# A change to a kernel

A Trainium2 kernel in raw Bass. Each change is traced through the code before it is run; then its result is given, and at the end why.

## The inputs

From the reference program:

~~~python
kernel_name = 'mk_conv_seq_d2_conv_nchw512_r2_0c22c0'
~~~

The reference program's inputs, by name, type and shape:

~~~text
x: float32 [4, 256, 32, 32]
L0_conv_Wb: float32 [256, 256]
L0_conv_Wc: float32 [256, 256]
L0_conv_Wd: float32 [256, 256]
L0_conv_gamma: float32 [1]
L1_conv_gamma: float32 [256]
L1_conv_beta: float32 [256]
L1_conv_wq: float32 [256, 256]
L1_conv_bq: float32 [256]
L1_conv_wk: float32 [256, 256]
L1_conv_bk: float32 [256]
L1_conv_wv: float32 [256, 256]
L1_conv_bv: float32 [256]
L1_conv_wp: float32 [256, 256]
L1_conv_bp: float32 [256]
~~~

## The kernel

This version passes the check below. Parts that the changes do not touch are left out, as marked.

~~~python
from contextlib import ExitStack
import concourse.bass as bass
from concourse import mybir
F32 = mybir.dt.float32
F32R = mybir.dt.float32r
ALU = mybir.AluOpType
ACT = mybir.ActivationFunctionType
AX_X = mybir.AxisListType.X
P = 128
IMAGES = 4
C = 256
KT = C // P
N = 1024
H = 512
NT = N // P
HEADS = 4
HD = C // HEADS
PAIRS = HEADS // 2
GROUP = C // 32
EPS = 1e-5
QSCALE = HD ** -0.5
T0_IMAGE = NT
T1_IMAGE = HEADS * NT
T1_BASE = IMAGES * T0_IMAGE
LAG = 2
FIRST_A = ["a0", "a1", "a2", "a3"]
D_STEPS = [1, 2, 4, 5]
# ... lines 28 to 33 left out
def ends(parts):
    return [g if isinstance(g, str) else g[0] for g in parts if isinstance(g, str) or g[1] == g[2] - 1]
D_GROUPS = ["d0", "d1", "d2", "d3"]
# ... lines 37 to 46 left out
GN_STEP = 13
AV_PARTS = 4
# ... lines 49 to 54 left out
PAIR_ENDS = ["prev_av7", "av1", "av3", "av5"]
WARM_UP = (10, 8)
SUM_BEHIND, PAIR_BEHIND = 1, 2
DVE_TILES = 1
EPILOGUE_AV, EPILOGUE_OUT = ["left_av", "right_av"], ["left_out", "right_out"]
SIDE = H // 2
NORM_STEPS0 = [3, 4, 5, 6]
NORM_STEPS1 = [5, 9, 13, 17]
X_HALVES = 2
def of_image(parts, first=False, last=False):
    def has(name):
        return not ((first and name.startswith("prev_")) or (last and name.startswith("next_"))
                    or (not first and name.startswith("first_")))
    return [g for g in parts if has(g if isinstance(g, str) else g[0])]
STRETCHES = {"first_a": (FIRST_A, 1), "layer0": (PARTS0, IMAGES - 1), "layer0_last": (PARTS0_LAST, 1),
# ... lines 70 to 89 left out
PLACES, BASES = place_groups()
class Plan:
    def __init__(self, stretch, repeat=0):
        self.names = ends(STRETCHES[stretch][0])
        self.places = PLACES[stretch]
        self.base = BASES[stretch] + len(self.names) * repeat
        self.first, self.last = stretch == "layer1_first", stretch == "layer1_last"
    def has(self, name):
        return name in self.names
    def number(self, name):
        return self.base + self.names.index(name)
    def bank(self, name):
        return self.places[name][0]
    def before(self, name):
        return self.base + self.places[name][1]
    def until(self, name, kinds):
        return sum(n.removeprefix("prev_").removeprefix("next_").removeprefix("first_").startswith(kinds)
                   for n in self.names[:self.names.index(name) + 1])
def plan0(i, last=False):
    return Plan("layer0_last") if last else Plan("layer0", i)
def plan1(i):
    if isinstance(i, int) and i == 0:
        return Plan("layer1_first")
    if isinstance(i, int) and i == IMAGES - 1:
        return Plan("layer1_last")
    return Plan("layer1", i - 1)
EXP_CREDIT = 2
TRANS_CREDIT = 4
SPLIT_CREDIT = 2
GROUP_CREDIT = 6
EVAC_CREDIT = 2
FREE_CREDIT = 1
BQ, BK, BV, BP, GNW, GNB, GAMMA = 0, 2, 4, 6, 8, 10, 12
NVEC = 13
GN_SETS = [(0, IMAGES - 1), (IMAGES - 1, IMAGES)]
WEIGHTS = ["b", "c", "d", "q", "k", "v", "p"]
LATER_WEIGHTS = WEIGHTS[2:]
def products(his, los):
    (ah, bh), (al, bl) = his, los
    return [(ah, bh), (al, bh), (ah, bl)]
def build(nc, x, weights, vecs, out):
    y_dram = nc.dram_tensor("y_scratch", (IMAGES, KT, P, N), F32, kind="Internal").ap()
    ctx = ExitStack()
    with ctx:
        def sb(name, shape, dt=F32, scope=ctx):
            return scope.enter_context(nc.sbuf_tensor(name, shape, dt))
        def sem(name):
            return ctx.enter_context(nc.semaphore(name))
        vec = sb("vec", [P, NVEC])
# ... lines 139 to 154 left out
        w_hi = {w: sb(f"w{w}_hi", [P, KT, C], F32R) for w in "dqkvp"}
        w_lo = {w: sb(f"w{w}_lo", [P, KT, C], F32R) for w in "dqkvp"}
        start = ExitStack()
        w_raw = {w: sb(f"w{w}_raw", [P, KT, C], F32, start) for w in "bc"}
        w_later = sb("w_later", [P, len(LATER_WEIGHTS), KT, C], F32, start)
        w_raw.update({w: w_later[:, n, :, :] for n, w in enumerate(LATER_WEIGHTS)})
        bc_hi = {w: sb(f"w{w}_hi", [P, KT, C], F32R, start) for w in "bc"}
        bc_lo = {w: sb(f"w{w}_lo", [P, KT, C], F32R, start) for w in "bc"}
# ... lines 163 to 179 left out
        sb("unused", [P, 3 * N], F32, layer0)
        d_hi = sb("d_hi", [P, NT, C], F32R, layer0)
        d_lo = sb("d_lo", [P, NT, C], F32R, layer0)
        y_out = sb("y_out", [P, 4, H], F32, layer0)
        layer0.close()
        q_st = sb("q_st", [P, HEADS, N], F32R)
        k_st = sb("k_st", [P, 2, HEADS, N], F32R)
        qk = sb("qk", [P, 2, 2, H], F32R)
        v_st = sb("v_st", [P, NT, HEADS, 2, HD], F32R)
        o_sum = sb("o_sum", [P, 2, H])
        o_hi = sb("o_hi", [P, KT, H], F32R)
        o_lo = sb("o_lo", [P, KT, H], F32R)
        y_res = sb("y_res", [P, 2, H])
        scores = ctx.enter_context(nc.psum_tensor("scores", [P, 2, N], F32))
        trans = ctx.enter_context(nc.psum_tensor("trans", [P, 2, H], F32))
        acc = ctx.enter_context(nc.psum_tensor("acc", [P, 2, H], F32))
        consts_ready = sem("consts_ready")
        vec_loaded = sem("vec_loaded")
        w_loaded = sem("w_loaded")
        later_loaded = sem("later_loaded")
        w_high = sem("w_high")
        w_split = sem("w_split")
        x_loaded = [sem("x_loaded0"), sem("x_loaded1")]
        x_high = sem("x_high")
        x_split = sem("x_split")
        res_loaded = sem("res_loaded")
        y_ready = sem("y_ready")
        y_stored = sem("y_stored")
        scores_ready = sem("scores_ready")
        max_ready = sem("max_ready")
        exp_ready = sem("exp_ready")
        rsum_ready = sem("rsum_ready")
        prob_ready = sem("prob_ready")
        last_prob_ready = sem("last_prob_ready")
        transposed = sem("transposed")
        pt_high = sem("pt_high")
        pt_split = sem("pt_split")
        acc_done = sem("acc_done")
        acc_high = sem("acc_high")
        acc_evac = sem("acc_evac")
        gn_chain = sem("gn_chain")
        gn_var_ready = sem("gn_var_ready")
        gn_root_ready = sem("gn_root_ready")
# ... lines 223 to 236 left out
        out_stored = sem("out_stored")
        pool_steps = sem("pool_steps")
        plan_first_a, plan_epilogue = Plan("first_a"), Plan("epilogue")
        CHUNK_DMA = 4 * 16
        QK_IMAGE = 4 * CHUNK_DMA
        def head_outputs(step):
            return [name for name in ends(step) if "av" in name]
        def other_groups(step):
            return [name for name in ends(step) if "av" not in name]
        def h_difference(engine, c):
            k, half = c // 2, c % 2
            cols = slice(half * H, (half + 1) * H)
            engine.tensor_tensor(h_lo[:, k, cols], y_in[:, k, half, :], h_hi[:, k, cols].bitcast(F32),
                                 ALU.subtract).then_inc(h_split, 1)
        def pair_difference(engine, pair):
            engine.tensor_tensor(o_lo[:, pair, :], o_sum[:, pair, :], o_hi[:, pair, :].bitcast(F32),
                                 ALU.subtract).then_inc(o_split, 1)
        def flat(ap):
            return ap.rearrange("p a b -> p (a b)")
        def pt_block(buf, half_slot, t, h):
            return buf[:, half_slot, 4 * h:4 * h + 4, (t % 4) * P:(t % 4 + 1) * P]
        def d_part(buf, n):
            return buf[:, 2 * n:2 * n + 2, :].rearrange("p a b -> p (a b)")
        def qk_bias(r):
            return vec[:, BK + r // 4:BK + r // 4 + 1] if r % 4 >= 2 else bq8[:, r // 4:r // 4 + 1]
        block = ctx.enter_context(nc.Block())
        @block.sync
        def _(sp):
            for s in (y_stored, out_stored, *qk_stacked):
                sp.sem_inc(s, FREE_CREDIT)
            for w in "bc":
                sp.dma_start(w_raw[w][:, :, :], weights[w].rearrange("(k p) c -> p k c", p=P)).then_inc(w_loaded, 16)
            def load_x(i):
                for half in range(X_HALVES):
                    cols = slice(half * H, (half + 1) * H)
                    sp.dma_start(x_raw[:, :, cols], x[i, :, :, cols].rearrange("k p n -> p k n")).then_inc(x_loaded[half], 16)
            load_x(0)
            sp.dma_start(vec[:, :], vecs).then_inc(vec_loaded, 16)
            sp.dma_start(w_later[:, :, :, :].rearrange("p w k c -> p (w k) c"),
                         weights["later"].rearrange("w p c -> p w c")).then_inc(later_loaded, 16)
            def evacuated(plan, name):
                sp.wait_ge(acc_evac, EVAC_CREDIT + plan.number(name) + 1)
            def restack(plan, name):
                r = int(name[-1])
# ... lines 281 to 283 left out
                for n in range(2):
                    head, rows = 2 * pair + n, slice(n * HD, (n + 1) * HD)
                    for u in range(2):
                        if is_k:
                            dst, src = k_st[u * HD:(u + 1) * HD, :, head, cols], qk[rows, slot, :, :]
                        else:
                            dst, src = q_st[u * HD:(u + 1) * HD, head, cols], qk[rows, slot, u, :]
                        sp.dma_start(dst.bitcast(F32), src.bitcast(F32)).then_inc(qk_stacked[slot], 16)
            def load_y(i):
                sp.dma_start(y_in[:, :, :, :], y_dram[i].rearrange("k p (a n) -> p k a n", a=2)).then_inc(y_loaded, 16)
            def image0(i, last):
                plan = plan0(i, last)
                sp.wait_ge(y_stored, FREE_CREDIT + i * 64)
                for a in range(4):
                    sp.dma_start(y_out[:, a, :], x[i, a % 2, :, (a // 2) * H:(a // 2 + 1) * H]).then_inc(res_loaded, 16)
                if last:
                    load_y(0)
                else:
                    sp.wait_ge(x_split, X_HALVES * (i + 1))
                    load_x(i + 1)
                for name in plan.names:
                    if name.startswith("next_qk"):
                        restack(plan, name)
                    elif name.startswith("av"):
                        a = int(name[-1])
                        sp.wait_ge(y_ready, 4 * i + a + 1)
                        sp.dma_start(y_dram[i, a % 2, :, (a // 2) * H:(a // 2 + 1) * H], y_out[:, a, :])\
                            .then_inc(y_stored, 16)
# ... lines 312 to 314 left out
            def load_residual(i, half):
                sp.wait_ge(out_stored, FREE_CREDIT + 64 * i + 32 * half)
                for o in range(2):
                    sp.dma_start(y_res[:, o, :], y_dram[i, o, :, half * H:(half + 1) * H]).then_inc(yres_loaded, 16)
            def store(plan, name, i):
                n = int(name[-1])
                evacuated(plan, name)
                sp.dma_start(out[i, n % 2, :, (n // 2) * H:(n // 2 + 1) * H], y_res[:, n % 2, :]).then_inc(out_stored, 16)
            def image1(i):
                plan = plan1(i)
                if plan.first:
                    restack(plan, "first_qk6")
                    sp.wait_ge(y_stored, FREE_CREDIT + IMAGES * 64)
                restack(plan, "qk7")
                if not plan.last:
                    sp.wait_ge(h_split, 4 * i + 4)
                    load_y(i + 1)
                if not plan.first:
                    store(plan, "prev_out2", i - 1)
                    store(plan, "prev_out3", i - 1)
                load_residual(i, 0)
                for name in plan.names:
                    if name.startswith("next_qk"):
                        restack(plan, name)
                    elif name.startswith("out"):
                        store(plan, name, i)
                load_residual(i, 1)
            image1(0)
            with sp.Fori(1, IMAGES - 1) as i:
                image1(i)
            image1(IMAGES - 1)
            for side, name in enumerate(EPILOGUE_OUT):
                cols = slice(side * SIDE, (side + 1) * SIDE)
                evacuated(plan_epilogue, name)
                sp.dma_start(out[IMAGES - 1, :, :, H:2 * H][:, :, cols].rearrange("k p n -> p k n"),
                             y_res[:, :, cols]).then_inc(out_stored, 16)
            sp.wait_ge(out_stored, FREE_CREDIT + IMAGES * 64)
        @block.gpsimd
        def _(pool):
            pool.sem_inc(o_split, FREE_CREDIT)
            nc.gpsimd.memset(ident[:, :], 0.0).then_inc(consts_ready, 1)
            nc.gpsimd.memset(gavg[:, :], 1.0 / GROUP).then_inc(consts_ready, 1)
            pool.wait_ge(consts_ready, 2)
            nc.gpsimd.affine_select(out=ident[:, :], in_=ident[:, :], compare_op=ALU.not_equal, fill=1.0,
                                    base=0, pattern=[[-1, P]], channel_multiplier=1).then_inc(consts_ready, 1)
            groups = gavg[:, :].rearrange("p (g c) -> p g c", c=GROUP)
            nc.gpsimd.affine_select(out=groups, in_=groups, compare_op=ALU.is_ge, fill=0.0, base=0,
                                    pattern=[[-GROUP, P // GROUP], [0, GROUP]], channel_multiplier=1).then_inc(consts_ready, 1)
            nc.gpsimd.memset(minus_half[:, :, :], -0.5).then_inc(consts_ready, 1)
            pool.wait_ge(consts_ready, 5)
            nc.gpsimd.affine_select(out=groups, in_=groups, compare_op=ALU.is_ge, fill=0.0, base=GROUP - 1,
                                    pattern=[[GROUP, P // GROUP], [0, GROUP]], channel_multiplier=-1).then_inc(consts_ready, 1)
            def wait_scalar(semaphore, value):
                pool.wait_ge(semaphore, value)
                pool.sem_inc(pool_steps, 1)
            def normalise(t0, t):
                wait_scalar(rsum_ready, t0 + t + 1)
                p = prob[:, t % 2, :]
                nc.gpsimd.tensor_scalar(p, p, rsum[:, t % 2:t % 2 + 1], 1.0, ALU.mult, ALU.mult)\
                    .then_inc(prob_ready, 1)
            def norm_chunk(n, c):
                k, half = c // 2, c % 2
                if c == 0:
                    wait_scalar(y_loaded, 16 * n + 16)
                    wait_scalar(gn_affine, n + 1)
                y = y_in[:, k, half, :]
                nc.gpsimd.tensor_scalar(y, y, gn_now[:, k:k + 1], gn_now[:, KT + k:KT + k + 1],
                                        ALU.mult, ALU.add).then_inc(h_full, 1)
            def norm_chunk_low(n, c):
                pool.wait_ge(h_high, 4 * n + c + 1)
                h_difference(nc.gpsimd, c)
            def norm_squares(n):
                images = slice(*GN_SETS[n])
                pool.wait_ge(gn_dev_ready, n + 1)
                nc.gpsimd.tensor_tensor(gn_sqdev[:, images, :], gn_dev[:, images, :], gn_dev[:, images, :],
                                        ALU.mult).then_inc(gn_squared, 1)
            def norm_root(n):
                images = slice(*GN_SETS[n])
                pool.wait_ge(gn_var_ready, n + 1)
                nc.gpsimd.tensor_tensor(gn_root[:, images, :], gn_var[:, images, :], minus_half[:, images, :],
                                        ALU.pow).then_inc(gn_root_ready, 1)
            def norm_step(n, s):
                if s - 2 in NORM_STEPS1:
                    norm_chunk_low(n, NORM_STEPS1.index(s - 2))
                if s in NORM_STEPS1:
                    norm_chunk(n, NORM_STEPS1.index(s))
# ... lines 401 to 412 left out
            def pair_low(i, j):
                pool.wait_ge(o_high, 4 * i + j // 2 + 1)
                pair_difference(nc.gpsimd, (j // 2) % 2)
            def pairs_of(i, names):
                for name in names:
                    if name in PAIR_ENDS:
                        pair_low(i - 1 if name == "prev_av7" else i, int(name[-1]))
            def image1(i):
                plan = plan1(i)
                for s in range(T1_IMAGE):
                    if s + 1 < T1_IMAGE - DVE_TILES or not plan.last:
                        normalise(T1_BASE + T1_IMAGE * i, s + 1)
                    if plan.first and s == GN_STEP + SUM_BEHIND:
                        norm_squares(1)
                    if plan.first and s == 17:
                        norm_root(1)
                    if not plan.last:
                        norm_step(i + 1, s)
                    if s >= PAIR_BEHIND:
                        pairs_of(i, [name for name in head_outputs(STEPS1[s - PAIR_BEHIND]) if plan.has(name)])
# ... lines 433 to 437 left out
        def _(act):
            act.sem_inc(exp_ready, EXP_CREDIT)
            def wait_acc(number):
                act.wait_ge(acc_done, GROUP_CREDIT + number + 1)
            def exp(t0, t):
                act.wait_ge(max_ready, t0 + t + 1)
                act.wait_ge(transposed, TRANS_CREDIT + 2 * (t0 + t) - 2)
                nc.scalar.activation(prob[:, t % 2, :], scores[:, t % 2, :], ACT.Exp,
                                     bias=negmax[:, t % 2:t % 2 + 1], scale=1.0,
                                     accum_out=rowsum[:, t % 2:t % 2 + 1]).then_inc(exp_ready, 1)
            def trans_high(t0, t, av_before):
                if t % 4 == 0 and av_before is not None:
                    wait_acc(av_before)
                for h in range(2):
                    act.wait_ge(transposed, TRANS_CREDIT + 2 * (t0 + t) + h + 1)
                    nc.scalar.activation(pt_block(pt_hi, (t // 4) % 2, t, h),
                                         trans[:, h, :].rearrange("p (j n) -> p j n", n=P),
                                         ACT.Copy).then_inc(pt_high, 1)
            def weight_high(w):
                nc.scalar.activation(flat(w_hi[w]), flat(w_raw[w]), ACT.Copy,
                                     scale=QSCALE if w == "q" else 1.0).then_inc(w_high, 1)
            def x_part_high(i, half):
                act.wait_ge(x_loaded[half], 16 * i + 16)
                cols = slice(half * H, (half + 1) * H)
                nc.scalar.activation(x_hi[:, :, cols], x_raw[:, :, cols], ACT.Copy).then_inc(x_high, 1)
            def high(dst, plan, name):
                wait_acc(plan.number(name))
                nc.scalar.activation(dst, acc[:, plan.bank(name), :], ACT.Copy).then_inc(acc_high, 1)
            def a_high(plan, name):
                a = int(name[-1])
                high(a_hi[:, a % 2, (a // 2) * H:(a // 2 + 1) * H], plan, name)
            act.wait_ge(w_loaded, 2 * 16)
            weight_high("b")
            weight_high("c")
            for ct in range(KT):
                wait_acc(ct)
                nc.scalar.activation(wk_hi[:, ct, :], acc[:, ct, 0:C], ACT.Copy).then_inc(acc_high, 1)
            x_part_high(0, 0)
            x_part_high(0, 1)
            act.wait_ge(later_loaded, 16)
            for name, w in zip(FIRST_A, LATER_WEIGHTS):
                a_high(plan_first_a, name)
                weight_high(w)
            weight_high(LATER_WEIGHTS[-1])
            def chunk_high(plan, name, i):
                r = int(name[-1])
                act.wait_ge(qk_stacked[r % 2], FREE_CREDIT + QK_IMAGE * i + CHUNK_DMA * (r // 2))
                wait_acc(plan.number(name))
                nc.scalar.activation(qk[:, r % 2, 0, :], acc[:, plan.bank(name), :], ACT.Identity,
                                     bias=qk_bias(r), scale=1.0).then_inc(acc_high, 1)
            def norm_chunk_high(n, c):
                k, half = c // 2, c % 2
                act.wait_ge(h_full, 4 * n + c + 1)
                nc.scalar.activation(h_hi[:, k, half * H:(half + 1) * H], y_in[:, k, half, :], ACT.Copy)\
                    .then_inc(h_high, 1)
            def image0(i, last):
                plan, t0 = plan0(i, last), T0_IMAGE * i
                def trans(t):
                    before = BASES["layer0"] + len(LAYER0) * (i - 1) + LAYER0.index("av3" if t >= 4 else "av1")
                    trans_high(t0, t, before)
# ... lines 498 to 522 left out
            def values_high(plan, name):
                v = int(name[-1])
                wait_acc(plan.number(name))
                for j in range(2):
                    ins = nc.scalar.activation(
                        v_st[:, 2 * v + j, :, 0, :],
                        acc[:, plan.bank(name), j * C:(j + 1) * C].rearrange("p (h d) -> p h d", d=HD), ACT.Copy)
                ins.then_inc(acc_high, 1)
            def output_rows(plan, name, i):
                j = int(name[-1])
                pair = (j // 2) % 2
                rows = slice((j % 2) * HD, (j % 2 + 1) * HD)
                wait_acc(plan.number(name))
                if j % 2 == 0:
                    act.wait_ge(o_split, FREE_CREDIT + 4 * i + max(j // 2 - 1, 0))
                nc.scalar.activation(o_sum[rows, pair, :], acc[HD:2 * HD, plan.bank(name), :], ACT.Identity,
                                     bias=vec[rows, BV + pair:BV + pair + 1], scale=1.0).then_inc(o_part, 1)
            def pair_high(plan, name, i):
                pair = (int(name[-1]) // 2) % 2
                act.wait_ge(acc_evac, EVAC_CREDIT + plan.number(name) + 1)
                nc.scalar.activation(o_hi[:, pair, :], o_sum[:, pair, :], ACT.Copy).then_inc(o_high, 1)
            def pairs_of(plan, step, i):
                for name in ends(step):
                    if plan.has(name) and name in PAIR_ENDS:
                        pair_high(plan, name, i - 1 if name == "prev_av7" else i)
# ... lines 548 to 562 left out
            def image1(i):
                plan, t1 = plan1(i), T1_BASE + T1_IMAGE * i
                for s in range(T1_IMAGE):
                    j = s // 4
                    if j >= 2:
                        before = plan.number(f"av{j - 2}")
                    elif plan.first:
                        before = None
                    elif j == 1:
                        before = plan.number("prev_av7")
                    else:
                        before = plan.base - (LAYER1[::-1].index("av6") + 1)
                    if s >= SUM_BEHIND:
                        evacuate(plan, head_outputs(STEPS1[s - SUM_BEHIND]), i)
                    if s >= PAIR_BEHIND:
                        pairs_of(plan, STEPS1[s - PAIR_BEHIND], i)
                    if plan.last and s == T1_IMAGE - 1:
                        evacuate(plan, head_outputs(STEPS1[s]), i)
                    trans_high(t1, s, before)
                    if s + LAG < T1_IMAGE or not plan.last:
                        exp(t1, s + LAG)
                    if not plan.last and s - 1 in NORM_STEPS1:
                        norm_chunk_high(i + 1, NORM_STEPS1.index(s - 1))
                    evacuate(plan, other_groups(STEPS1[s]), i)
                if not plan.last:
                    evacuate(plan, head_outputs(STEPS1[T1_IMAGE - 1]), i)
# ... lines 589 to 592 left out
            for side, name in enumerate(EPILOGUE_AV):
                cols = slice(side * SIDE, (side + 1) * SIDE)
                wait_acc(plan_epilogue.number(name))
                nc.scalar.activation(o_sum[HD:2 * HD, 1, cols], acc[HD:2 * HD, plan_epilogue.bank(name), 0:SIDE],
                                     ACT.Identity, bias=vec[HD:2 * HD, BV + 1:BV + 2], scale=1.0).then_inc(o_part, 1)
                act.wait_ge(acc_evac, EVAC_CREDIT + plan_epilogue.number(name) + 1)
                nc.scalar.activation(o_hi[:, 1, cols], o_sum[:, 1, cols], ACT.Copy).then_inc(o_high, 1)
        @block.vector
        def _(dve):
            dve.sem_inc(acc_evac, EVAC_CREDIT)
            dve.sem_inc(pt_split, SPLIT_CREDIT)
            def row_max(t0, t):
                dve.wait_ge(scores_ready, t0 + t + 1)
                nc.vector.tensor_reduce(negmax[:, t % 2:t % 2 + 1], scores[:, t % 2, :], AX_X, ALU.max,
                                        negate=True).then_inc(max_ready, 1)
            def recip(t0, t):
                dve.wait_ge(exp_ready, EXP_CREDIT + t0 + t + 1)
                nc.vector.reciprocal(rsum[:, t % 2:t % 2 + 1], rowsum[:, t % 2:t % 2 + 1]).then_inc(rsum_ready, 1)
            def normalise_last(t0, t):
                dve.wait_ge(rsum_ready, t0 + t + 1)
                p = prob[:, t % 2, :]
                nc.vector.tensor_scalar(p, p, rsum[:, t % 2:t % 2 + 1], 1.0, ALU.mult, ALU.mult)\
                    .then_inc(last_prob_ready, 1)
            def trans_low(t0, t):
                for h in range(2):
                    dve.wait_ge(pt_high, 2 * (t0 + t) + h + 1)
                    slot = (t // 4) % 2
                    nc.vector.tensor_tensor(pt_block(pt_lo, slot, t, h),
                                            trans[:, h, :].rearrange("p (j n) -> p j n", n=P),
                                            pt_block(pt_hi, slot, t, h).bitcast(F32),
                                            ALU.subtract).then_inc(pt_split, 1)
            def wait_acc(number):
                dve.wait_ge(acc_done, GROUP_CREDIT + number + 1)
            links = [0]
            def link(instructions):
                for ins in instructions:
                    ins.then_inc(gn_chain, 1)
                links[0] += len(instructions)
                dve.wait_ge(gn_chain, links[0])
            def norm_channels(n):
                first, end = GN_SETS[n]
                for m in range(KT * first, KT * end):
                    nc.vector.bn_aggr(gn_mv[:, m // KT, m % KT, :], y_stats[:, m * 12:(m + 1) * 12])\
                        .then_inc(gn_stats, 1)
            def norm_deviations(n, plan, name="gn0"):
                images = slice(*GN_SETS[n])
                size = GN_SETS[n][1] - GN_SETS[n][0]
                avg = acc[:, plan.bank(name), 0:size * KT * 2].rearrange("p (i k v) -> p i k v", k=KT, v=2)
                wait_acc(plan.number(name))
                nc.vector.tensor_copy(gn_mean[:, images, :], avg[:, :, :, 0]).then_inc(gn_chain, 1)
                links[0] += 1
                nc.vector.tensor_copy(gn_var[:, images, :], avg[:, :, :, 1]).then_inc(acc_evac, 1)
                dve.wait_ge(gn_chain, links[0])
                nc.vector.tensor_tensor(gn_dev[:, images, :], gn_mv[:, images, :, 0], gn_mean[:, images, :],
                                        ALU.subtract).then_inc(gn_dev_ready, 1)
            def norm_variance(n, plan, name="gn1"):
                images = slice(*GN_SETS[n])
                size = GN_SETS[n][1] - GN_SETS[n][0]
                dev = acc[:, plan.bank(name), 0:size * KT].rearrange("p (i k) -> p i k", k=KT)
                wait_acc(plan.number(name))
                dve.wait_ge(acc_evac, EVAC_CREDIT + plan.number(name.replace("1", "0")) + 1)
                nc.vector.scalar_tensor_tensor(gn_var[:, images, :], dev, EPS, gn_var[:, images, :],
                                               ALU.add, ALU.add).then_inc(acc_evac, 1)
                dve.wait_ge(acc_evac, EVAC_CREDIT + plan.number(name) + 1)
                dve.sem_inc(gn_var_ready, 1)
            def norm_affine(n):
# ... lines 659 to 665 left out
                link([nc.vector.tensor_tensor(gn_scale[:, m, KT:2 * KT], vec[:, GNB:GNB + KT],
                                              gn_scale[:, m, KT:2 * KT], ALU.subtract) for m in images])
            def norm_low(c):
                dve.wait_ge(h_high, c + 1)
                h_difference(nc.vector, c)
            def norm_next(m):
                nc.vector.tensor_copy(gn_now[:, :], gn_scale[:, m, :]).then_inc(gn_affine, 1)
            def weight_low(w):
                dve.wait_ge(w_high, WEIGHTS.index(w) + 1)
                nc.vector.scalar_tensor_tensor(flat(w_lo[w]), flat(w_raw[w]), QSCALE if w == "q" else 1.0,
                                               flat(w_hi[w]).bitcast(F32), ALU.mult, ALU.subtract).then_inc(w_split, 1)
            def x_part_low(i, half):
                dve.wait_ge(x_high, X_HALVES * i + half + 1)
                cols = slice(half * H, (half + 1) * H)
                nc.vector.tensor_tensor(x_lo[:, :, cols], x_raw[:, :, cols], x_hi[:, :, cols].bitcast(F32),
                                        ALU.subtract).then_inc(x_split, 1)
            def low(lo, hi, plan, name, highs):
                dve.wait_ge(acc_high, highs)
                nc.vector.tensor_tensor(lo, acc[:, plan.bank(name), :], hi.bitcast(F32),
                                        ALU.subtract).then_inc(acc_evac, 1)
            def a_low(plan, name, highs):
                a = int(name[-1])
                cols = slice((a // 2) * H, (a // 2 + 1) * H)
                low(a_lo[:, a % 2, cols], a_hi[:, a % 2, cols], plan, name, highs)
            weight_low("b")
            weight_low("c")
            for ct in range(KT):
                dve.wait_ge(acc_high, ct + 1)
                nc.vector.tensor_tensor(wk_lo[:, ct, :], acc[:, ct, 0:C], wk_hi[:, ct, :].bitcast(F32),
                                        ALU.subtract).then_inc(acc_evac, 1)
            x_part_low(0, 0)
            x_part_low(0, 1)
            for n, (name, w) in enumerate(zip(FIRST_A, LATER_WEIGHTS)):
                a_low(plan_first_a, name, KT + n + 1)
                weight_low(w)
            weight_low(LATER_WEIGHTS[-1])
            dve.wait_ge(vec_loaded, 16)
            nc.vector.tensor_scalar(bq8[:, :], vec[:, BQ:BQ + 2], QSCALE, None, ALU.mult).then_inc(w_split, 1)
            HIGH0 = KT + len(FIRST_A)
            KINDS0, KINDS1 = ("d", "a0", "a1", "a2", "a3", "qk"), ("v", "qk")
            HIGH_IMAGE0 = plan0(0).until(LAYER0[-1], KINDS0)
            HIGH_LAYER0 = HIGH0 + HIGH_IMAGE0 * (IMAGES - 1) + plan0(IMAGES - 1, True).until("next_qk5", KINDS0)
            HIGH_IMAGE1 = plan1(1).until(plan1(1).names[-1], KINDS1)
            def chunk_low(plan, name, highs):
                r = int(name[-1])
                dve.wait_ge(acc_high, highs)
                nc.vector.scalar_tensor_tensor(qk[:, r % 2, 1, :], acc[:, plan.bank(name), :], qk_bias(r),
                                               qk[:, r % 2, 0, :].bitcast(F32),
                                               ALU.add, ALU.subtract).then_inc(acc_evac, 1)
            def image0(i, last):
                plan, t0 = plan0(i, last), T0_IMAGE * i
                highs = HIGH0 + HIGH_IMAGE0 * i
                def result(a):
                    if a == 0:
                        dve.wait_ge(res_loaded, 64 * i + 64)
                    wait_acc(plan.number(f"av{a}"))
                    nc.vector.scalar_tensor_tensor(y_out[:, a, :], acc[:, plan.bank(f"av{a}"), :],
                                                   vec[:, GAMMA:GAMMA + 1], y_out[:, a, :],
                                                   ALU.mult, ALU.add).then_inc(acc_evac, 1)
                    dve.wait_ge(acc_evac, EVAC_CREDIT + plan.number(f"av{a}") + 1)
                    col = ((i * KT + a % 2) * 2 + a // 2) * 6
                    nc.vector.bn_stats(y_stats[:, bass.ds(col, 6)], y_out[:, a, :]).then_inc(y_ready, 1)
                if last:
                    dve.wait_ge(y_ready, 4 * (IMAGES - 1))
# ... lines 730 to 773 left out
            def values_low(plan, name, highs):
                v = int(name[-1])
                dve.wait_ge(acc_high, highs)
                for j in range(2):
                    ins = nc.vector.tensor_tensor(
                        v_st[:, 2 * v + j, :, 1, :],
                        acc[:, plan.bank(name), j * C:(j + 1) * C].rearrange("p (h d) -> p h d", d=HD),
                        v_st[:, 2 * v + j, :, 0, :].bitcast(F32), ALU.subtract)
                ins.then_inc(acc_evac, 1)
            def output_add(plan, name, i):
                j = int(name[-1])
                pair = (j // 2) % 2
                rows = slice((j % 2) * HD, (j % 2 + 1) * HD)
                dve.wait_ge(o_part, 8 * i + j + 1)
                nc.vector.tensor_tensor(o_sum[rows, pair, :], acc[0:HD, plan.bank(name), :],
                                        o_sum[rows, pair, :], ALU.add).then_inc(acc_evac, 1)
            def result(plan, name, i):
                n = int(name[-1])
                o = n % 2
                wait_acc(plan.number(name))
                dve.wait_ge(yres_loaded, 64 * i + 32 * (n // 2) + 32)
                nc.vector.scalar_tensor_tensor(y_res[:, o, :], acc[:, plan.bank(name), :],
                                               vec[:, BP + o:BP + o + 1], y_res[:, o, :],
                                               ALU.add, ALU.add).then_inc(acc_evac, 1)
            def evacuate(plan, names, i, highs_before):
                for name in names:
# ... lines 800 to 818 left out
            def image1(i):
                plan, t1 = plan1(i), T1_BASE + T1_IMAGE * i
                highs = HIGH_LAYER0 + (0 if plan.first else 1 + HIGH_IMAGE1 * i)
                for s in range(T1_IMAGE):
                    if s + 1 < T1_IMAGE or not plan.last:
                        recip(t1, s + 1)
                        if plan.last and s + 1 >= T1_IMAGE - DVE_TILES:
                            normalise_last(t1, s + 1)
                    late = plan.first and s < AV_PARTS
                    if s >= SUM_BEHIND and not late:
                        evacuate(plan, other_groups(STEPS1[s - SUM_BEHIND]), i, highs)
                    if s + LAG < T1_IMAGE or not plan.last:
                        row_max(t1, s + LAG)
                    if s >= SUM_BEHIND and late:
                        evacuate(plan, other_groups(STEPS1[s - SUM_BEHIND]), i, highs)
                    if plan.last and s == T1_IMAGE - 1:
                        evacuate(plan, head_outputs(STEPS1[s]), i, highs)
                    trans_low(t1, s)
                    if s >= SUM_BEHIND:
                        evacuate(plan, head_outputs(STEPS1[s - SUM_BEHIND]), i, highs)
                    if s == 1 and not plan.last:
                        dve.wait_ge(h_split, 4 * i + 4)
                        norm_next(i + 1)
                    if s == 18 and plan.first:
                        norm_affine(1)
                if not plan.last:
                    evacuate(plan, ends(STEPS1[T1_IMAGE - 1]), i, highs)
            image1(0)
            with dve.Fori(1, IMAGES - 1) as i:
                image1(i)
            image1(IMAGES - 1)
            for side, name in enumerate(EPILOGUE_AV):
                cols = slice(side * SIDE, (side + 1) * SIDE)
                dve.wait_ge(o_part, 8 * IMAGES + side)
                nc.vector.tensor_tensor(o_sum[HD:2 * HD, 1, cols], acc[0:HD, plan_epilogue.bank(name), 0:SIDE],
                                        o_sum[HD:2 * HD, 1, cols], ALU.add).then_inc(acc_evac, 1)
                dve.wait_ge(o_high, 4 * IMAGES + side)
                nc.vector.tensor_tensor(o_lo[:, 1, cols], o_sum[:, 1, cols], o_hi[:, 1, cols].bitcast(F32),
                                        ALU.subtract).then_inc(side_split, 1)
            dve.wait_ge(yres_loaded, 64 * IMAGES)
            for side, name in enumerate(EPILOGUE_OUT):
                cols = slice(side * SIDE, (side + 1) * SIDE)
                wait_acc(plan_epilogue.number(name))
                for o in range(KT):
                    ins = nc.vector.scalar_tensor_tensor(
                        y_res[:, o, cols], acc[:, plan_epilogue.bank(name), o * SIDE:(o + 1) * SIDE],
                        vec[:, BP + o:BP + o + 1], y_res[:, o, cols], ALU.add, ALU.add)
                ins.then_inc(acc_evac, 1)
        @block.tensor
        def _(pe):
            pe.sem_inc(transposed, TRANS_CREDIT)
            pe.sem_inc(acc_done, GROUP_CREDIT)
            def run(dst, pairs, starts=True, stops=True):
                for n, (w, m) in enumerate(pairs):
                    ins = nc.tensor.matmul(dst, w, m, start=(starts and n == 0),
                                           stop=(stops and n == len(pairs) - 1))
                return ins
            def bank_free(plan, name):
                pe.wait_ge(acc_evac, EVAC_CREDIT + plan.before(name) + 1)
            def group(plan, name, pairs, cols=slice(0, H), part=0, parts=1):
                if part == 0:
                    bank_free(plan, name)
                size = len(pairs) // parts
                ins = run(acc[:, plan.bank(name), cols], pairs[part * size:(part + 1) * size],
                          part == 0, part == parts - 1)
                if part == parts - 1:
                    ins.then_inc(acc_done, 1)
            def evacuated(number):
                pe.wait_ge(acc_evac, EVAC_CREDIT + number + 1)
            def over_k(w, m):
                return [pair for k in range(KT)
                        for pair in products((w(0, k), m(0, k)), (w(1, k), m(1, k)))]
            def transpose_tile(t0, t, last=False):
                if last and t >= T1_IMAGE - DVE_TILES:
                    pe.wait_ge(last_prob_ready, t - (T1_IMAGE - DVE_TILES) + 1)
                else:
                    pe.wait_ge(prob_ready, t0 + t + 1)
                for h in range(2):
                    pe.wait_ge(pt_split, 2 * (t0 + t) + h + 1)
                    for b in range(4):
                        j = 4 * h + b
                        ins = nc.tensor.transpose(trans[:, h, b * P:(b + 1) * P],
                                                  prob[:, t % 2, j * P:(j + 1) * P], ident[:, :])
                    ins.then_inc(transposed, 1)
            w = lambda name: (lambda part, k, cols: (w_hi, w_lo)[part][name][:, k, cols])
            wb, wc, wd, wq, wk, wv, wp = (w(n) for n in "bcdqkvp")
            abc = lambda part, k, cols: (wk_hi, wk_lo)[part][:, k, cols]
            col = lambda n, size: slice(n * size, (n + 1) * size)
            def warm_up(times):
                for _ in range(times):
                    nc.tensor.matmul(trans[:, 0, 0:P], ident[:, :], ident[:, :], start=True, stop=True)
            pe.wait_ge(consts_ready, 3)
            warm_up(WARM_UP[0])
            pe.wait_ge(w_split, 2)
            for ct in range(KT):
                run(acc[:, ct, 0:C], over_k(lambda part, k: wb(part, k, col(ct, P)),
                                            lambda part, k: wc(part, k, slice(0, C)))).then_inc(acc_done, 1)
            pe.wait_ge(consts_ready, 6)
            warm_up(WARM_UP[1])
            evacuated(1)
            def a_group(plan, name):
                a = int(name[-1])
                group(plan, name, over_k(lambda part, k: abc(part, k, col(a % 2, P)),
                                         lambda part, k: (x_hi, x_lo)[part][:, k, col(a // 2, H)]))
            for n, name in enumerate(FIRST_A):
                rows, cols = col(n % 2, P), col(n // 2, H)
                dst = acc[:, plan_first_a.bank(name), :]
                pe.wait_ge(x_high, n // 2 + 1)
                bank_free(plan_first_a, name)
                run(dst, [(abc(part, k, rows), x_hi[:, k, cols]) for k in range(KT) for part in range(2)], stops=False)
                pe.wait_ge(x_split, n // 2 + 1)
                run(dst, [(abc(0, k, rows), x_lo[:, k, cols]) for k in range(KT)], starts=False).then_inc(acc_done, 1)
            h_part = lambda part, k, cols: (h_hi, h_lo)[part][:, k, cols]
            def chunk(plan, name, part=0, parts=1):
                r = int(name[-1])
                wt = wk if r % 4 >= 2 else wq
                group(plan, name, over_k(lambda part, k: wt(part, k, col(r // 4, P)),
                                         lambda part, k: h_part(part, k, col(r % 2, H))),
                      part=part, parts=parts)
            def norm_group(plan, name, n, src, width):
                first, end = GN_SETS[n]
                rhs = src[:, first:end].rearrange("p i k v -> p (i k v)" if width == 2 else "p i k -> p (i k)")
                group(plan, name, [(gavg[:, :], rhs)], slice(0, (end - first) * KT * width))
            def two_tiles(plan, name, n, source, weight):
                bank_free(plan, name)
                for j in range(2):
                    ins = run(acc[:, plan.bank(name), col(j, C)],
                              over_k(lambda part, k: source(part, k, col(2 * n + j, P)),
                                     lambda part, k: weight(part, k, slice(0, C))))
                ins.then_inc(acc_done, 1)
            def scores1(i, t1, s):
                head, tile = (s // 4) % 4, 4 * (s // 16) + s % 4
                if s in (0, 8):
                    for slot in range(2):
                        pe.wait_ge(qk_stacked[slot], FREE_CREDIT + QK_IMAGE * i + CHUNK_DMA * (2 if s == 0 else 4))
                pe.wait_ge(exp_ready, t1 + s + 1)
                for mh in range(2):
                    ins = run(scores[:, s % 2, col(mh, H)],
                              [(q_st[:, head, col(tile, P)], k_st[:, part, head, col(mh, H)]) for part in range(2)])
                ins.then_inc(scores_ready, 1)
            def image0(i, last):
                plan, t0 = plan0(i, last), T0_IMAGE * i
                def scores0(s):
                    pe.wait_ge(exp_ready, t0 + s + 1)
                    for mh in range(2):
                        ins = run(scores[:, s % 2, col(mh, H)],
                                  over_k(lambda part, k: (a_hi, a_lo)[part][:, k, col(s, P)],
                                         lambda part, k: (x_hi, x_lo)[part][:, k, col(mh, H)]))
                    ins.then_inc(scores_ready, 1)
                def values(n, part, parts):
                    half, ct = n // 2, n % 2
# ... lines 970 to 976 left out
                def project_d(n):
                    if n == 0:
                        pe.wait_ge(w_split, len(WEIGHTS) + 1)
                    two_tiles(plan, f"d{n}", n, lambda part, k, cols: (x_hi, x_lo)[part][:, k, cols], wd)
                for s in range(T0_IMAGE):
# ... lines 982 to 1017 left out
            def project_v(plan, name):
                two_tiles(plan, name, int(name[-1]), h_part, wv)
            def values(plan, name, part, parts, t1):
                j = int(name[-1])
                if part == 0:
                    pe.wait_ge(pt_split, SPLIT_CREDIT + 2 * t1 + 8 * (j + 1))
                if name == "av0":
                    evacuated(plan.number(f"v{part}"))
                group(plan, name, [(v_st[:, b, j % 4, :, :].rearrange("p v d -> p (v d)"), src[:, j % 2, b, :])
                                   for b in range(NT) for src in (pt_hi, pt_lo)], part=part, parts=parts)
            def project_out(plan, name, i, part, parts):
                n = int(name[-1])
                if n % 2 == 0:
                    pe.wait_ge(o_split, FREE_CREDIT + 4 * i + n + (1 if part + 1 < parts else 2))
                group(plan, name, over_k(lambda part, k: wp(part, k, col(n % 2, P)),
                                         lambda part, k: (o_hi, o_lo)[part][:, k, :]), part=part, parts=parts)
            def run_groups(plan, step, i, t1):
                for g in step:
# ... lines 1036 to 1056 left out
                    else:
                        project_out(plan, name, i, part, parts)
            def side_values(side, part=0, parts=1):
                if part == 0:
                    pe.wait_ge(pt_split, SPLIT_CREDIT + 2 * (T1_BASE + T1_IMAGE * IMAGES - 2 * (1 - side)))
                group(plan_epilogue, EPILOGUE_AV[side], [
                    (v_st[:, b, HEADS - 1, :, :].rearrange("p v d -> p (v d)"), src[:, 1, b, col(side, SIDE)])
                    for b in range(NT) for src in (pt_hi, pt_lo)], slice(0, SIDE), part, parts)
            def image1(i):
                plan, t1 = plan1(i), T1_BASE + T1_IMAGE * i
                for s in range(T1_IMAGE):
                    if plan.first and s == 0:
                        run_groups(plan, STEPS1[s], i, t1)
                    if s + LAG < T1_IMAGE:
                        scores1(i, t1, s + LAG)
                    elif not plan.last:
                        scores1(i + 1, t1 + T1_IMAGE, s + LAG - T1_IMAGE)
                    groups_first = plan.last and s >= T1_IMAGE - 2
                    if groups_first:
                        run_groups(plan, STEPS1[s], i, t1)
                    if plan.last and s == T1_IMAGE - 1:
                        side_values(0, 0, 2)
                    transpose_tile(t1, s, plan.last)
                    if not (plan.first and s == 0) and not groups_first:
                        run_groups(plan, STEPS1[s], i, t1)
            image1(0)
            with pe.Fori(1, IMAGES - 1) as i:
                image1(i)
            image1(IMAGES - 1)
            side_values(0, 1, 2)
            side_values(1)
            pe.wait_ge(o_split, FREE_CREDIT + 4 * IMAGES - 1)
            for side, name in enumerate(EPILOGUE_OUT):
                pe.wait_ge(side_split, side + 1)
                bank_free(plan_epilogue, name)
                for o in range(KT):
                    ins = run(acc[:, plan_epilogue.bank(name), col(o, SIDE)],
                              over_k(lambda part, k: wp(part, k, col(o, P)),
                                     lambda part, k: (o_hi, o_lo)[part][:, k, col(side, SIDE)]))
                ins.then_inc(acc_done, 1)
_IN = {"x": "x", "b": "L0_conv_Wb", "c": "L0_conv_Wc", "d": "L0_conv_Wd", "q": "L1_conv_wq",
       "k": "L1_conv_wk", "v": "L1_conv_wv", "p": "L1_conv_wp"}
def kernel(**inputs):
    import numpy as np
    import concourse.bacc as bacc
    from concourse.bass_utils import run_bass_kernel_spmd
    x = np.ascontiguousarray(inputs["x"])
    arrays = {
        "in_x": x.reshape(IMAGES, KT, P, N),
    }
    for w in "bc":
        arrays[f"in_w{w}"] = np.ascontiguousarray(inputs[_IN[w]])
    arrays["in_wlater"] = np.ascontiguousarray(
        np.stack([np.asarray(inputs[_IN[w]]).T for w in LATER_WEIGHTS]).reshape(-1, P, C))
    columns = [np.asarray(inputs[n]).reshape(KT, P).T for n in (
        "L1_conv_bq", "L1_conv_bk", "L1_conv_bv", "L1_conv_bp", "L1_conv_gamma", "L1_conv_beta")]
    columns.append(np.broadcast_to(np.asarray(inputs["L0_conv_gamma"]).reshape(1, 1), (P, 1)))
    arrays["in_vecs"] = np.ascontiguousarray(np.concatenate(columns, axis=1))
    nc = bacc.Bacc("TRN2", target_bir_lowering=False, num_devices=1)
    t = {n: nc.dram_tensor(n, a.shape, F32, kind="ExternalInput").ap() for n, a in arrays.items()}
    out = nc.dram_tensor("out_0", (IMAGES, KT, P, N), F32, kind="ExternalOutput").ap()
    build(nc, t["in_x"], {w: t[f"in_w{w}"] for w in ("b", "c", "later")}, t["in_vecs"], out)
    r = run_bass_kernel_spmd(nc, [arrays], core_ids=[0])
    return r.results[0]["out_0"].reshape(IMAGES, C, 32, 32)
~~~

## The check

Each version is built for the chip and then run in the instruction-level simulator with its race detector on. The run must end, and the outputs must be finite and agree with the reference within bounds. A version can fail by a data race, a semaphore race, a deadlock, NaN or inf, wrong values, a read of memory that it has not written, or a refusal by the build. The simulator fills memory that was never written with NaN and refuses most reads of bytes that still belong to an earlier tile. The race detector takes semaphore waits and drains, with what follows from them, as order. Queue order serves between TensorE's matmuls and transposes, except in the row-tile case below; on another engine it does not order a compute instruction's write after an earlier compute instruction's read, whatever the distance. It also counts as data races, when nothing orders them, two engines on one PSUM bank and 32-partition quadrant, reads included; two matmuls from different row tiles of one tiling mode into one bank and quadrant; and two Pool instructions in which different Q7 cores both read or both write the same 16 partitions, the cores being counted from each operand's start partition. A wait on an engine's compute instruction covers its earlier compute instructions. Most reads of SBUF or PSUM bytes last written under another tensor's name are refused, padding included.

## Change 1, to the kernel above

~~~diff
--- before.py
+++ after.py
@@ -198,6 +198,10 @@
         w_loaded = sem("w_loaded")
         later_loaded = sem("later_loaded")
         w_high = sem("w_high")
+        first_high = sem("first_high")
+        first_split = sem("first_split")
+        last_out = sem("last_out")
+        last_result = sem("last_result")
         w_split = sem("w_split")
         x_loaded = [sem("x_loaded0"), sem("x_loaded1")]
         x_high = sem("x_high")
@@ -345,10 +349,11 @@
             image1(IMAGES - 1)
             for side, name in enumerate(EPILOGUE_OUT):
                 cols = slice(side * SIDE, (side + 1) * SIDE)
-                evacuated(plan_epilogue, name)
-                sp.dma_start(out[IMAGES - 1, :, :, H:2 * H][:, :, cols].rearrange("k p n -> p k n"),
-                             y_res[:, :, cols]).then_inc(out_stored, 16)
-            sp.wait_ge(out_stored, FREE_CREDIT + IMAGES * 64)
+                for o in range(KT):
+                    sp.wait_ge(last_result, KT * side + o + 1)
+                    sp.dma_start(out[IMAGES - 1, o, :, H + side * SIDE:H + (side + 1) * SIDE], y_res[:, o, cols])\
+                        .then_inc(out_stored, 16)
+            sp.wait_ge(out_stored, FREE_CREDIT + IMAGES * 64 + 2 * 16)
         @block.gpsimd
         def _(pool):
             pool.sem_inc(o_split, FREE_CREDIT)
@@ -467,8 +472,10 @@
                 a = int(name[-1])
                 high(a_hi[:, a % 2, (a // 2) * H:(a // 2 + 1) * H], plan, name)
             act.wait_ge(w_loaded, 2 * 16)
-            weight_high("b")
-            weight_high("c")
+            for k in range(KT):
+                for w in "bc":
+                    nc.scalar.activation(w_hi[w][:, k, :], w_raw[w][:, k, :], ACT.Copy)\
+                        .then_inc(first_high if k == 0 else w_high, 1)
             for ct in range(KT):
                 wait_acc(ct)
                 nc.scalar.activation(wk_hi[:, ct, :], acc[:, ct, 0:C], ACT.Copy).then_inc(acc_high, 1)
@@ -687,8 +694,11 @@
                 a = int(name[-1])
                 cols = slice((a // 2) * H, (a // 2 + 1) * H)
                 low(a_lo[:, a % 2, cols], a_hi[:, a % 2, cols], plan, name, highs)
-            weight_low("b")
-            weight_low("c")
+            for k in range(KT):
+                for n, w in enumerate("bc"):
+                    dve.wait_ge(first_high if k == 0 else w_high, n + 1)
+                    nc.vector.tensor_tensor(w_lo[w][:, k, :], w_raw[w][:, k, :], w_hi[w][:, k, :].bitcast(F32),
+                                            ALU.subtract).then_inc(first_split if k == 0 else w_split, 1)
             for ct in range(KT):
                 dve.wait_ge(acc_high, ct + 1)
                 nc.vector.tensor_tensor(wk_lo[:, ct, :], acc[:, ct, 0:C], wk_hi[:, ct, :].bitcast(F32),
@@ -858,12 +868,11 @@
             dve.wait_ge(yres_loaded, 64 * IMAGES)
             for side, name in enumerate(EPILOGUE_OUT):
                 cols = slice(side * SIDE, (side + 1) * SIDE)
-                wait_acc(plan_epilogue.number(name))
                 for o in range(KT):
-                    ins = nc.vector.scalar_tensor_tensor(
+                    dve.wait_ge(last_out, KT * side + o + 1)
+                    nc.vector.scalar_tensor_tensor(
                         y_res[:, o, cols], acc[:, plan_epilogue.bank(name), o * SIDE:(o + 1) * SIDE],
-                        vec[:, BP + o:BP + o + 1], y_res[:, o, cols], ALU.add, ALU.add)
-                ins.then_inc(acc_evac, 1)
+                        vec[:, BP + o:BP + o + 1], y_res[:, o, cols], ALU.add, ALU.add).then_inc(last_result, 1)
         @block.tensor
         def _(pe):
             pe.sem_inc(transposed, TRANS_CREDIT)
@@ -909,10 +918,17 @@
                     nc.tensor.matmul(trans[:, 0, 0:P], ident[:, :], ident[:, :], start=True, stop=True)
             pe.wait_ge(consts_ready, 3)
             warm_up(WARM_UP[0])
-            pe.wait_ge(w_split, 2)
-            for ct in range(KT):
-                run(acc[:, ct, 0:C], over_k(lambda part, k: wb(part, k, col(ct, P)),
-                                            lambda part, k: wc(part, k, slice(0, C)))).then_inc(acc_done, 1)
+            for k in range(KT):
+                if k == 0:
+                    pe.wait_ge(first_split, 2)
+                else:
+                    pe.wait_ge(w_split, 2)
+                for ct in range(KT):
+                    ins = run(acc[:, ct, 0:C], products((wb(0, k, col(ct, P)), wc(0, k, slice(0, C))),
+                                                        (wb(1, k, col(ct, P)), wc(1, k, slice(0, C)))),
+                              k == 0, k == KT - 1)
+                    if k == KT - 1:
+                        ins.then_inc(acc_done, 1)
             pe.wait_ge(consts_ready, 6)
             warm_up(WARM_UP[1])
             evacuated(1)
@@ -1090,10 +1106,9 @@
                 pe.wait_ge(side_split, side + 1)
                 bank_free(plan_epilogue, name)
                 for o in range(KT):
-                    ins = run(acc[:, plan_epilogue.bank(name), col(o, SIDE)],
-                              over_k(lambda part, k: wp(part, k, col(o, P)),
-                                     lambda part, k: (o_hi, o_lo)[part][:, k, col(side, SIDE)]))
-                ins.then_inc(acc_done, 1)
+                    run(acc[:, plan_epilogue.bank(name), col(o, SIDE)],
+                        over_k(lambda part, k: wp(part, k, col(o, P)),
+                               lambda part, k: (o_hi, o_lo)[part][:, k, col(side, SIDE)])).then_inc(last_out, 1)
 _IN = {"x": "x", "b": "L0_conv_Wb", "c": "L0_conv_Wc", "d": "L0_conv_Wd", "q": "L1_conv_wq",
        "k": "L1_conv_wk", "v": "L1_conv_wv", "p": "L1_conv_wp"}
 def kernel(**inputs):
~~~

### Trace

1. The hunks in order.
- Four new semaphores: `first_high`, `first_split`, `last_out`, `last_result`.
- SP epilogue: four stores of `y_res[:, o, cols]`, each behind `last_result`; the final `out_stored` wait grows by 32.
- ACT prologue: `w_hi["b"]`, `w_hi["c"]` written per k; k=0 increments `first_high`, k=1 increments `w_high`.
- DVE prologue: `w_lo` per k by `tensor_tensor`; k=0 increments `first_split`, k=1 increments `w_split`.
- DVE epilogue: `wait_acc` replaced by a wait on `last_out` per o; the `acc_evac` increment replaced by `last_result` per o. Reads `acc[:, bank, o*SIDE:(o+1)*SIDE]`.
- PE prologue: k outer, ct inner, into `acc[:, ct, 0:C]`.
- PE epilogue: `last_out` incremented after each o group, no `acc_done` increment.

2. Names and operands. `w_hi` is built for "dqkvp" only; the passing code calls `weight_high("b")` with `w_hi[w]`, so the b and c entries come from left-out lines after `bc_hi`, and the new lines index the same dictionaries. `w_hi[w][:, k, :]` is [128, 256] F32R written by an ACT Copy; `w_lo[w][:, k, :]` is written by a DVE subtract whose two SBUF inputs both start at partition 0. The scale for b and c was 1.0, so `raw - hi` is the same value as `raw*1.0 - hi`. No new memory is allocated.

3. ACT and DVE prologue counts. ACT waits `w_loaded >= 32`, then writes b0 (`first_high`=1), c0 (2), b1 (`w_high`=1), c1 (2). DVE waits `first_high >= 1` for b0, `>= 2` for c0, `w_high >= 1` for b1, `>= 2` for c1; each wait names the very instruction that wrote the `w_hi` slice read. Does the later numbering shift? `weight_low("d")` waits `w_high >= WEIGHTS.index("d") + 1` = 3, and d's copy is still the third increment. `w_split` receives b1 and c1 (2), then five later weights (7), then `bq8` (8), matching `pe.wait_ge(w_split, len(WEIGHTS) + 1)`. DVE's read of `w_raw` is ordered after the DMA through ACT's wait on `w_loaded`. The counts are unchanged.

4. PE prologue. `acc` is [128, 2, 512] fp32, so `acc[:, 0]` and `acc[:, 1]` are 2 KiB each, one bank each. For k=0 PE waits `first_split >= 2` and runs three matmuls into bank 0 (first with `start=True`), then three into bank 1 (first with `start=True`). For k=1 it waits `w_split >= 2` and adds three to each with `start=False`. Can ct=1's start clear the written-bits of ct=0's open group? The Trainium skill, page "PSUM — Partial Sum Buffer", states that the first matmul of a group clears bits only in the bank that holds its output. The two open groups sit in different banks, so the k=1 matmuls accumulate. `acc_done` rises to `GROUP_CREDIT`+1 after ct=0 and +2 after ct=1, as `wait_acc(ct)` expects. ACT reads bank 0 while PE finishes bank 1: separate banks. `w_split >= 2` can only be met by c1, since DVE's next increment (d) lies behind `acc_high` waits that follow these matmuls.

5. Removed increments in the epilogue. `acc_done` for "left_out" and "right_out" was waited on, in the printed lines, only by DVE's removed `wait_acc`. `acc_evac` for them was waited on by SP's removed `evacuated`. `bank_free(plan_epilogue, "right_out")` waits for the previous user of its bank; `place_groups` is left out, so whether that user is "left_out" is not shown. If it were, PE would wait for a removed increment, but only after "left_out" has run, which is after the accesses of step 7.

6. SP epilogue. Before: three full images give 192, the last image's out0 and out1 give 32, two epilogue stores give 32, total 256 = `IMAGES * 64`. Now four epilogue stores give 64, total 288 = 256 + 2*16, plus `FREE_CREDIT`. Store (side, o) waits `last_result >= 2*side + o + 1`: 1, 2, 3, 4, each the DVE instruction that wrote `y_res[:, o, cols]`. The destinations `out[3, o, :, 512:768]` and `out[3, o, :, 768:1024]` are disjoint and cover the second half of both k tiles. The store side closes on those waits.

7. PE against DVE in the epilogue. `SIDE` = 256. For side 0 PE waits `side_split >= 1` and `bank_free`, then runs o=0: six matmuls into `acc[:, bank, 0:256]`, the last with `.then_inc(last_out, 1)`, giving 1. It then runs o=1: six matmuls into `acc[:, bank, 256:512]`, the same bank since `plan_epilogue.bank(name)` does not depend on o, all 128 partitions, giving 2. No wait stands between the two `run` calls.
DVE at o=0 executes `dve.wait_ge(last_out, KT * side + o + 1)` with value 1 and reads `acc[:, bank, 0:256]` on all 128 partitions.
Is that read ordered against the o=1 matmuls? The wait on 1 covers the o=0 matmuls and earlier PE work only. DVE's other waits (`yres_loaded`, `o_high`, `o_part`) concern work that does not depend on the o=1 matmuls. PE does not wait on `last_result` anywhere, so the o=1 writes are not placed after the read either. The passing code used one `acc_done` increment after both o groups, which placed DVE's first read after all twelve matmuls; that order is gone.
The columns are disjoint, but the Trainium skill, page "PSUM — Partial Sum Buffer", states that two engines on one bank and quadrant collide whether or not they touch the same bytes, and the check counts such a pair as a data race. Columns 0:256 and 256:512 are bytes 0 to 1023 and 1024 to 2047 of one bank, and all four quadrants are shared. The DVE read at o=0 and the TensorE writes at o=1 are an unordered pair on one bank.

8. Remaining trips. At side 0, o=1, DVE waits `last_out >= 2`, which covers all writes to that bank. At side 1, o=0 waits for 3 while PE's o=1 group into the same bank is unordered with it, the same pattern again. On values: o=1's `start=True` clears bits, not data, so columns 0:256 keep their sums.

9. Weighing. The prologue rewrite keeps every count and accumulates in separate banks. The store counts add up. The unordered pair of step 7 follows from the printed lines alone and holds on every schedule, because no semaphore links the DVE read at `last_out >= 1` with the o=1 matmuls. The possible hang of step 5 depends on an unseen bank placement and would come later than this pair. The forecast is a PSUM bank conflict in the epilogue, reported as a data race between TensorE's o=1 writes and VectorE's o=0 read of the "left_out" bank.

Verdict before the run: it fails with a data race (chance of passing: 5 in 100).

### Result

The version failed with a data race.

~~~text
PsumBankConflict: PSUM bank conflict (core 0): DVE READ(acc) and the earlier PE WRITE(acc) both use PSUM bank 6, partitions 0-31, and nothing orders them: the earlier instruction is PE instruction #3890 and engine DVE is only synchronized with PE instructions through #3884.
Prior Instruction I-7901 :  PE Matmult out=[dt.float32@acc_set+256:[[1024, 128], [1, 256]]] in=[dt.float32r@o_lo_set+512:[[1024, 128], [1, 256]], dt.float32r@wp_hi_set+384:[[512, 128], [1, 128]]] start_tensor_calc=False stop_tensor_calc=True tile_size=(128, 128) tile_position=(0, 0)  update:S[last_out]++1
Current Instruction I-4182 : DVE TensorScalarPtr wait:S[last_out]>=1 out=[dt.float32@y_res_set:[[1024, 128], [1, 256]]] in=[dt.float32@acc_set:[[1024, 128], [1, 256]], dt.float32@vec_set+6:[[13, 128], [1, 1]], dt.float32@y_res_set:[[1024, 128], [1, 256]]] op0=AluOpType.add reverse0=False op1=AluOpType.add reverse1=False apply_transpose=False is_tensor_scalar_addr=False is_scalar_tensor_tensor=True is_tensor_tensor_scan=False negate_second_output=False  update:S[last_result]++1
~~~

## Trying a fix

Step 7 found it: `last_out` >= 1 covers PE through #3884, while #3890, the sixth o=1 matmul at `acc_set+256`, shares bank 6 with the DVE read. Each (side, o) result needs its own bank; idle `scores` has four, curing side 1 too and avoiding step 5's `bank_free`.

~~~diff
--- before.py
+++ after.py
@@ -872,5 +872,5 @@
                     dve.wait_ge(last_out, KT * side + o + 1)
                     nc.vector.scalar_tensor_tensor(
-                        y_res[:, o, cols], acc[:, plan_epilogue.bank(name), o * SIDE:(o + 1) * SIDE],
+                        y_res[:, o, cols], scores[:, side, o * H:o * H + SIDE],
                         vec[:, BP + o:BP + o + 1], y_res[:, o, cols], ALU.add, ALU.add).then_inc(last_result, 1)
         @block.tensor
@@ -1105,7 +1105,6 @@
             for side, name in enumerate(EPILOGUE_OUT):
                 pe.wait_ge(side_split, side + 1)
-                bank_free(plan_epilogue, name)
                 for o in range(KT):
-                    run(acc[:, plan_epilogue.bank(name), col(o, SIDE)],
+                    run(scores[:, side, o * H:o * H + SIDE],
                         over_k(lambda part, k: wp(part, k, col(o, P)),
                                lambda part, k: (o_hi, o_lo)[part][:, k, col(side, SIDE)])).then_inc(last_out, 1)
~~~

Offsets 0 and `H` on both sides name four separate banks, so each `last_out` count covers every write to the bank that DVE reads. The last transpose waits on `last_prob_ready`, which follows the final exponential and row maximum, so old `scores` reads are ordered before the reuse. Dropping `bank_free` is safe because the output groups no longer touch `acc`. The counts stay unchanged; what remains is a second fault hidden in the epilogue stores, which seems unlikely. Chance of passing: 91 in 100.

The patched version passed the check.

The run confirms that no bank conflict or deadlock remains; it was not made on a chip. The patch cures the fault and keeps the per-group waits and stores. It gives up only the `acc` placement and the `bank_free` wait that guarded it. The cause's "needs its own bank" is too strong: a `last_out` wait for both groups of a side would also order the pair, at the cost of their overlap. No run tested dropping `bank_free` alone.

## Why change 1 failed

The rule is the Trainium skill's, page "PSUM — Partial Sum Buffer": two engines must not use one bank and quadrant unordered, even at disjoint columns. Before the change, one `acc_done` increment after both o groups, met by `wait_acc`, protected DVE's reads of that bank.

A chip would be harmed too where the accesses overlap: the page reports `PSUM_COLLISION`, status 1004, and wrong reads (not run).

The trace in hindsight. Step 7 decided it. One clause of step 5 is false: it puts the end of "left_out" after the accesses of step 7, but nothing orders DVE's o=0 read before that end, and the message calls the PE write the earlier one. The read does not depend on the "right_out" wait, so step 5's conclusion that the hang would not hide this pair stands. The counts recompute: `w_split` 2 + 5 + 1 = 8, `out_stored` 192 + 32 + 64 = 288.

Step 2 rested on left-out lines for the b and c entries of `w_hi`; the patched version keeps that prologue and passes, which settles steps 2 to 4 for the check. Step 5's possible hang rested on `place_groups` and stays open; the patched version drops that `bank_free` wait. Step 8's repeat at side 1 is absent from the patched version, which gives each group a bank.

To carry over. When one completion increment after several matmul groups is split into one per group so that evacuation starts earlier, check which PSUM bank each group writes. A reader released by the first increment can collide with later groups in the same bank and quadrant, disjoint columns or not, unless another wait orders them.
